# Attention phase: three-deep PSUM rings for the score and exponential passes, smaller shifted units, an earlier PV schedule, and one 8-bank PSUM tensor

A Trainium2 kernel in raw Bass, reviewed for correctness before it was run.

## The reference

~~~python
import numpy as np
import jax
import jax.numpy as jnp
def _softmax(x, axis=-1):
    return jax.nn.softmax(x, axis=axis)
def _gelu(x):
    return jax.nn.gelu(x, approximate=True)
def _silu(x):
    return jax.nn.silu(x)
def _sigmoid(x):
    return jax.nn.sigmoid(x)
def _layernorm(x, axis=-1, eps=1e-05):
    m = jnp.mean(x, axis=axis, keepdims=True)
    v = jnp.var(x, axis=axis, keepdims=True)
    return (x - m) / jnp.sqrt(v + eps)
def _scatter_add(tgt, idx, src, axis=0):
    return tgt.at[idx].add(src)
def _segment_sum(src, seg, n):
    return jax.ops.segment_sum(src, seg, n)
kernel_name = 'mk_seq_preln_d1_jaxref_r8_f7ae14'
def setup_inputs(seed: int=0):
    np.random.seed(seed)
    _w = jnp.asarray
    def _L0_attn_setup():
        import jax, jax.numpy as jnp
        import numpy as np
        DIM = 128
        HEADS = 16
        NEG = 10000000000.0
        def split_heads(v, heads):
            b, s, d = v.shape
            hd = d // heads
            v = v.reshape(b, s, hd, heads)
            return jnp.transpose(v, (0, 3, 1, 2))
        def merge_heads(v):
            b, h, s, hd = v.shape
            v = jnp.transpose(v, (0, 2, 3, 1))
            return v.reshape(b, s, h * hd)
        key = jax.random.key(seed)
        kx, kq, kk, kv, ko = jax.random.split(key, 5)
        x = jax.random.normal(kx, (2, 256, DIM), dtype=jnp.float32)
        qw = 0.05 * jax.random.normal(kq, (DIM, DIM), dtype=jnp.float32)
        kw = 0.05 * jax.random.normal(kk, (DIM, DIM), dtype=jnp.float32)
        vw = 0.05 * jax.random.normal(kv, (DIM, DIM), dtype=jnp.float32)
        ow = 0.05 * jax.random.normal(ko, (DIM, DIM), dtype=jnp.float32)
        return {'x': x, 'qw': qw, 'kw': kw, 'vw': vw, 'ow': ow}
    _L0_attn_in = _L0_attn_setup()
    def _L0_ffn_setup():
        import jax, jax.numpy as jnp
        import numpy as np
        D_MODEL, D_FF, N_EXPERTS, TOP_K = (128, 512, 8, 2)
        B, S = (2, 256)
        key = jax.random.key(seed)
        ks = jax.random.split(key, 7)
        scale = 0.02
        return {'x': jax.random.normal(ks[0], (B, S, D_MODEL), dtype=jnp.float32), 'W1': jax.random.normal(ks[1], (N_EXPERTS, D_MODEL, D_FF), dtype=jnp.float32) * scale, 'b1': jnp.zeros((N_EXPERTS, D_FF), dtype=jnp.float32), 'W2': jax.random.normal(ks[2], (N_EXPERTS, D_FF, D_MODEL), dtype=jnp.float32) * scale, 'b2': jnp.zeros((N_EXPERTS, D_MODEL), dtype=jnp.float32), 'Wg': jax.random.normal(ks[3], (D_MODEL, N_EXPERTS), dtype=jnp.float32) * scale, 'bg': jnp.zeros((N_EXPERTS,), dtype=jnp.float32)}
    _L0_ffn_in = _L0_ffn_setup()
    _d = {'L0_attn_x': _L0_attn_in['x'], 'L0_attn_qw': _L0_attn_in['qw'], 'L0_attn_kw': _L0_attn_in['kw'], 'L0_attn_vw': _L0_attn_in['vw'], 'L0_attn_ow': _L0_attn_in['ow'], 'L0_ffn_W1': _L0_ffn_in['W1'], 'L0_ffn_b1': _L0_ffn_in['b1'], 'L0_ffn_W2': _L0_ffn_in['W2'], 'L0_ffn_b2': _L0_ffn_in['b2'], 'L0_ffn_Wg': _L0_ffn_in['Wg'], 'L0_ffn_bg': _L0_ffn_in['bg']}
    _x0 = _d['L0_attn_x']
    _d['L0_attn_x'] = jax.random.normal(jax.random.fold_in(jax.random.key(seed), 1), (4, 512, 128), dtype=_x0.dtype)
    del _x0
    return _d
def reference(L0_attn_x, L0_attn_qw, L0_attn_kw, L0_attn_vw, L0_attn_ow, L0_ffn_W1, L0_ffn_b1, L0_ffn_W2, L0_ffn_b2, L0_ffn_Wg, L0_ffn_bg):
    def _L0_attn_ref(x, qw, kw, vw, ow):
        import jax, jax.numpy as jnp
        import numpy as np
        DIM = 128
        HEADS = 16
        NEG = 10000000000.0
        def split_heads(v, heads):
            b, s, d = v.shape
            hd = d // heads
            v = v.reshape(b, s, hd, heads)
            return jnp.transpose(v, (0, 3, 1, 2))
        def merge_heads(v):
            b, h, s, hd = v.shape
            v = jnp.transpose(v, (0, 2, 3, 1))
            return v.reshape(b, s, h * hd)
        b, s, d = x.shape
        Q = split_heads(x @ qw, HEADS)
        K = split_heads(x @ kw, HEADS)
        V = split_heads(x @ vw, HEADS)
        score = jnp.einsum('bhqd,bhkd->bhqk', Q, K) / jnp.sqrt(jnp.float32(d))
        causal = jnp.tril(jnp.ones((1, 1, s, s), dtype=score.dtype))
        score = score - NEG * (1.0 - causal)
        weights = jax.nn.softmax(score, axis=-1)
        attn = jnp.einsum('bhqk,bhkd->bhqd', weights, V)
        return merge_heads(attn) @ ow
    def _L0_ffn_ref(x, W1, b1, W2, b2, Wg, bg):
        import jax, jax.numpy as jnp
        import numpy as np
        D_MODEL, D_FF, N_EXPERTS, TOP_K = (128, 512, 8, 2)
        B, S = (2, 256)
        Bx, Sx, d = x.shape
        E = W1.shape[0]
        logits = jnp.einsum('bsd,de->bse', x, Wg) + bg
        topk_scores, topk_idx = jax.lax.top_k(logits, TOP_K)
        topk_scores = jax.nn.softmax(topk_scores, axis=-1)
        tokens = x.reshape(-1, d)
        idx_flat = topk_idx.reshape(-1, TOP_K)
        sc_flat = topk_scores.reshape(-1, TOP_K)
        comb = (jax.nn.one_hot(idx_flat, E, dtype=x.dtype) * sc_flat[..., None]).sum(axis=1)
        h = jnp.einsum('td,edf->etf', tokens, W1) + b1[:, None, :]
        even = (jnp.arange(E) % 2 == 0)[:, None, None]
        a = jnp.where(even, jax.nn.gelu(h, approximate=False), jax.nn.silu(h))
        y = jnp.einsum('etf,efd->etd', a, W2) + b2[:, None, :]
        out = jnp.einsum('te,etd->td', comb, y)
        return out.reshape(Bx, Sx, d)
    x = L0_attn_x
    x = x + _L0_attn_ref(_layernorm(x, axis=-1), L0_attn_qw, L0_attn_kw, L0_attn_vw, L0_attn_ow)
    x = x + _L0_ffn_ref(_layernorm(x, axis=-1), L0_ffn_W1, L0_ffn_b1, L0_ffn_W2, L0_ffn_b2, L0_ffn_Wg, L0_ffn_bg)
    return x
_drawn_inputs = setup_inputs
def setup_inputs(seed=0):
    import zlib
    import numpy as np
    out = dict(_drawn_inputs(seed))
    spreads = {'L0_ffn_b1': (0.0, 0.461), 'L0_ffn_b2': (0.0, 0.1), 'L0_ffn_bg': (0.0, 0.1)}
    factors = {'L0_attn_qw': 8.0, 'L0_attn_kw': 8.0}
    for name, (base, spread) in spreads.items():
        noise = np.random.default_rng([zlib.crc32(name.encode()), seed]).standard_normal(out[name].shape)
        drawn = base * np.exp(spread * noise) if base else spread * noise
        out[name] = jnp.asarray(drawn.astype(out[name].dtype))
    for name, factor in factors.items():
        out[name] = (out[name] * factor).astype(out[name].dtype)
    return out
~~~

## The kernel before

This version passed the check below.

~~~python
from contextlib import ExitStack
import concourse.bass as bass
from concourse import mybir
F32 = mybir.dt.float32
F32R = mybir.dt.float32r
BF16 = mybir.dt.bfloat16
ALU = mybir.AluOpType
ACT = mybir.ActivationFunctionType
AX_X = mybir.AxisListType.X
P = 128
BATCHES, SEQ = 4, 512
TILES = SEQ // P
HEADS, HD = 16, 8
R = 4
GROUPS = HEADS // R
STEPS = BATCHES * GROUPS
EXPERTS, FF = 8, 512
FT = FF // P
SCALE = float(P) ** -0.5
EPS = 1e-5
MASKED = -1e30
LAG = 3
UNITS = BATCHES * FT
PT_WIDTH = [SEQ - P * j for j in range(TILES)]
PT_AT = [R * sum(PT_WIDTH[:j]) for j in range(TILES)]
PT_SIZE = R * sum(PT_WIDTH)
SHIFTED = [(0, (0, 1)), (0, (2, 3)), (1, (0, 1)), (1, (2, 3)), (2, (0, 1, 2, 3)), (3, (0, 1, 2, 3))]
NSH = len(SHIFTED)
LAST_UNIT = {0: 1, 1: 3, 2: 4, 3: 5}
SCORES = [(r, t) for r in range(R) for t in range(TILES)]
NSC = len(SCORES)
SHIFTED_SLOT = {0: 0, 3: 1, 5: 2, 8: 3, 11: 4, 13: 5}
PV_SLOT = {2: 0, 6: 1, 10: 2, 12: 3}
FIRST_STEP, END_STEP = -4, 4 * (BATCHES - 1) + 8
def batch_at(n, offset):
    b, rest = divmod(n - offset, GROUPS)
    return b if rest == 0 and 0 <= b < BATCHES else None
def plan(n):
    valid = lambda k: 0 <= k < STEPS
    events = []
    def per_batch(name, offset):
        b = batch_at(n, offset)
        if b is not None:
            events.append((name, b, None))
    per_batch("ln2_normalise", 6)
    per_batch("ln1_stats", -4)
    if valid(n + 1):
        events.append(("max_transpose", n + 1, None))
    for slot in range(NSC):
        if valid(n + 2):
            events.append(("scores", n + 2, slot))
        if valid(n) and slot in SHIFTED_SLOT:
            events.append(("shifted", n, SHIFTED_SLOT[slot]))
        if valid(n - 1) and slot in PV_SLOT:
            events.append(("pv", n - 1, PV_SLOT[slot]))
        if slot == 1:
            per_batch("q_project", -3)
            per_batch("x2_transpose", 6)
        if slot == 3:
            per_batch("k_project", -3)
        if slot == 4 and valid(n - 2):
            events.append(("out_transpose", n - 2, None))
        if slot == 6:
            per_batch("ln1_normalise", -4)
        if slot == 8:
            per_batch("attn_transpose", 5)
        if slot == 9:
            per_batch("gate", 6)
        if slot == 13:
            per_batch("gate_finish", 6)
        if slot == 11:
            per_batch("weight_transpose", 7)
        if slot == 14:
            per_batch("v_project", 0)
            per_batch("project", 5)
        if slot == 15:
            per_batch("x_transpose", -4)
    return events
PLAN = [e for n in range(FIRST_STEP, END_STEP) for e in plan(n)]
SHARED = ("max_transpose", "q_project", "k_project", "x2_transpose", "out_transpose", "attn_transpose",
          "gate", "weight_transpose", "v_project", "project", "x_transpose")
SHARED_USE = {(e[0], e[1]): i for i, e in enumerate([e for e in PLAN if e[0] in SHARED])}
def build(nc, x, qw, kw, vw, ow, W1, b1, W2, b2, Wg, bg, out):
    with ExitStack() as ctx:
        def sb(name, shape, dt=F32):
            return ctx.enter_context(nc.sbuf_tensor(name, shape, dt))
        def sem(name):
            return ctx.enter_context(nc.semaphore(name))
        q_planes = nc.dram_tensor("q_planes", (2, HEADS, 4, HD, SEQ), F32, kind="Internal").ap()
        k_planes = nc.dram_tensor("k_planes", (2, HEADS, 4, HD, SEQ), F32, kind="Internal").ap()
        weight_rows = nc.dram_tensor("weight_rows", (BATCHES, EXPERTS, SEQ), F32, kind="Internal").ap()
        ident = sb("ident", [P, P])
        causal = sb("causal", [P, SEQ])
        minus_half = sb("minus_half", [P, TILES])
        rank = sb("rank", [P, EXPERTS])
        plane_const = sb("plane_const", [P, 2, SEQ])
        qw_s, kw_s, vw_s, ow_s = (sb(n, [P, P]) for n in ("qw_s", "kw_s", "vw_s", "ow_s"))
        wg_s = sb("wg_s", [P, EXPERTS])
        bg_s = sb("bg_s", [P, EXPERTS])
        xs = sb("xs", [P, BATCHES, TILES, P])
        stats = sb("stats", [P, TILES, 6])
        moments = sb("moments", [P, TILES, 2])
        var_eps = sb("var_eps", [P, TILES])
        rstd = sb("rstd", [P, TILES])
        xn = sb("xn", [P, TILES, P])
        xn_t = sb("xn_t", [P, SEQ])
        q_hi, q_lo, k_hi, k_lo = (sb(n, [P, SEQ], F32R) for n in ("q_hi", "q_lo", "k_hi", "k_lo"))
        q_stack = sb("q_stack", [P, GROUPS, R, SEQ], F32R)
        k_stack = sb("k_stack", [P, GROUPS, SEQ], F32R)
        v_ones = sb("v_ones", [P, TILES, HEADS, 32])
        row_max = sb("row_max", [P, 2, R * TILES])
        neg_max = sb("neg_max", [R * TILES, 2, P], F32R)
        scratch = sb("scratch", [P, 4, SEQ], BF16)
        p_t = sb("p_t", [P, 2, PT_SIZE])
        pv_s = sb("pv_s", [P, 2, SEQ])
        rsum = sb("rsum", [P, TILES, R])
        attn = sb("attn", [P, TILES, P])
        attn_t = sb("attn_t", [P, SEQ])
        x2n = sb("x2n", [P, TILES, P])
        x2n_t = sb("x2n_t", [P, SEQ])
        x_hi = sb("x_hi", [P, BATCHES, SEQ], F32R)
        x_lo = sb("x_lo", [P, BATCHES, SEQ], F32R)
        gate_f = sb("gate_f", [P, 8, TILES, EXPERTS])
        gate_s = sb("gate_s", [P, 9, TILES])
        weights = sb("weights", [P, EXPERTS, TILES])
        weights_t = sb("weights_t", [EXPERTS * TILES, P])
        w1_in = sb("w1_in", [P, 2, FF])
        w2_in = sb("w2_in", [P, 2, FT, P])
        w1_hi, w1_lo = (sb(n, [P, 2, FF], F32R) for n in ("w1_hi", "w1_lo"))
        w2_hi, w2_lo = (sb(n, [P, 2, FT, P], F32R) for n in ("w2_hi", "w2_lo"))
        b1_s = sb("b1_s", [P, 2, FT])
        b2_s = sb("b2_s", [P, 2])
        y_w = sb("y_w", [P, SEQ])
        acc = sb("acc", [P, BATCHES, SEQ])
        act_f = p_t[:, 0, 0:FT * SEQ].rearrange("p (f t) -> p f t", f=FT)
        weight_bc = p_t[:, 1, 0:2 * BATCHES * SEQ].rearrange("p (e t) -> p e t", e=2)
        act_hi = k_stack
        act_lo = q_stack[:, 0]
        bank_01 = ctx.enter_context(nc.psum_tensor("bank_01", [P, 2, SEQ], F32))
        bank_25 = ctx.enter_context(nc.psum_tensor("bank_25", [P, 4, SEQ], F32))
        bank_67 = ctx.enter_context(nc.psum_tensor("bank_67", [P, 2, SEQ], F32))
        ps_scores, ps_shifted = bank_01, bank_25
        ps_pv, ps_shared = bank_67[:, 0], bank_67[:, 1]
        ps_y, ps_h, ps_final = bank_01, bank_25, bank_67
        x0_loaded, x_loaded = sem("x0_loaded"), sem("x_loaded")
        w_loaded = sem("w_loaded")
        ident_ready, causal_ready, consts_ready = sem("ident_ready"), sem("causal_ready"), sem("consts_ready")
        stacks_cleared, v_cleared = sem("stacks_cleared"), sem("v_cleared")
        planes_cleared = sem("planes_cleared")
        dve_chain, pool_chain = sem("dve_chain"), sem("pool_chain")
        var_ready, rstd_ready = sem("var_ready"), sem("rstd_ready")
        xn_ready = sem("xn_ready")
        q_hi_ready, k_hi_ready = sem("q_hi_ready"), sem("k_hi_ready")
        planes_written = sem("planes_written")
        stack_loaded = [sem("stack_loaded_even"), sem("stack_loaded_odd")]
        max_loaded = [sem("max_loaded_even"), sem("max_loaded_odd")]
        scores_ready, max_done = sem("scores_ready"), sem("max_done")
        shared_filled, shared_drained = sem("shared_filled"), sem("shared_drained")
        shifted_ready, exp_done, causal_done = sem("shifted_ready"), sem("exp_done"), sem("causal_done")
        pv_done, pv_saved = sem("pv_done"), sem("pv_saved")
        x2n_ready, x2_split = sem("x2n_ready"), sem("x2_split")
        gap_ready, gap_exp = sem("gap_ready"), sem("gap_exp")
        weights_ready, weights_written = sem("weights_ready"), sem("weights_written")
        w12_loaded = [sem("w12_loaded_even"), sem("w12_loaded_odd")]
        aux_loaded = [sem("aux_loaded_even"), sem("aux_loaded_odd")]
        w12_split = sem("w12_split")
        h_ready = sem("h_ready")
        act_done = sem("act_done")
        lo_done = sem("lo_done")
        unit_done = sem("unit_done")
        y_free = sem("y_free")
        acc_done = sem("acc_done")
        final_ready, out_ready, out_stored = sem("final_ready"), sem("out_ready"), sem("out_stored")
        filled = lambda stage, n: SHARED_USE[stage, n] + 1
        drained = filled
        x_tiles = x.rearrange("b (t p) d -> p b t d", p=P)
        out_tiles = out.rearrange("b (t p) d -> p b t d", p=P)
        expert_of = lambda k: 2 * k if k < EXPERTS // 2 else 2 * (k - EXPERTS // 2) + 1
        block = ctx.enter_context(nc.Block())
        @block.sync
        def _(sp):
            sp.dma_start(xs[:, 0], x_tiles[:, 0]).then_inc(x0_loaded, 16)
            for dst, src in ((qw_s, qw), (kw_s, kw), (vw_s, vw), (ow_s, ow), (wg_s, Wg)):
                sp.dma_start(dst[:, :], src).then_inc(w_loaded, 16)
            sp.dma_start(bg_s[:, :], bg.rearrange("(a e) -> a e", a=1).to_broadcast([P, EXPERTS])).then_inc(w_loaded, 16)
            sp.wait_ge(consts_ready, 1)
            for par in range(2):
                for planes, c in ((q_planes, 0), (k_planes, 1)):
                    sp.dma_start(planes[par].rearrange("h c i t -> c h (i t)")[3],
                                 plane_const[:, c]).then_inc(planes_cleared, 16)
            sp.dma_start(xs[:, 1:], x_tiles[:, 1:]).then_inc(x_loaded, 16)
            def load_expert(k):
                e, slot = expert_of(k), k % 2
                if k >= 2:
                    sp.wait_ge(acc_done, 1 + BATCHES * (k - 1))
                sp.dma_start(w1_in[:, slot], W1[e]).then_inc(w12_loaded[slot], 16)
                sp.dma_start(w2_in[:, slot], W2[e].rearrange("(f p) d -> p f d", p=P)).then_inc(w12_loaded[slot], 16)
            def load_expert_aux(k):
                e, slot = expert_of(k), k % 2
                sp.dma_start(b1_s[:, slot], b1[e]).then_inc(aux_loaded[slot], 16)
                sp.dma_start(b2_s[:, slot:slot + 1], b2[e]).then_inc(aux_loaded[slot], 16)
                src = weight_rows[:, e]
                dst = weight_bc[:, slot].rearrange("p (b t) -> p b t", b=BATCHES)
                for b in range(BATCHES):
                    sp.dma_start(dst[:, b], src[b:b + 1].to_broadcast([P, SEQ])).then_inc(aux_loaded[slot], 16)
            def load_stacks(n):
                b, g = divmod(n, GROUPS)
                if n == 0:
                    sp.wait_ge(planes_cleared, 16 * 4)
                if n < GROUPS:
                    sp.wait_ge(stacks_cleared, n + 1)
                if g == 0:
                    sp.wait_ge(planes_written, 16 * 6 * (b + 1))
                if n >= GROUPS:
                    sp.wait_ge(shifted_ready, NSH * (n - GROUPS + 1))
                for r in range(R):
                    sp.dma_start(q_stack[32 * r:32 * r + 32, g, r].bitcast(F32),
                                 q_planes[b % 2][R * g + r].rearrange("c i t -> (c i) t"))\
                        .then_inc(stack_loaded[n % 2], 16)
                sp.dma_start(k_stack[:, g].bitcast(F32),
                             k_planes[b % 2][R * g:R * g + R].rearrange("r c i t -> (r c i) t"))\
                    .then_inc(stack_loaded[n % 2], 16)
            load_expert(0)
            load_expert(1)
            for stage, n, i in PLAN:
                if stage == "max_transpose":
                    sp.wait_ge(shared_drained, drained(stage, n))
                    for r in range(R):
                        row = 32 * r + 3 * HD
                        sp.dma_start(q_stack[row:row + 1, n % GROUPS, r].bitcast(F32),
                                     neg_max[r * TILES:(r + 1) * TILES, n % 2].bitcast(F32))\
                            .then_inc(max_loaded[n % 2], 16)
                if stage == "k_project":
                    b, par = n, n % 2
                    if b >= 2:
                        sp.wait_ge(stack_loaded[0], 16 * (R + 1) * 2 * (b - 1))
                        sp.wait_ge(stack_loaded[1], 16 * (R + 1) * 2 * (b - 1))
                    sp.wait_ge(shared_drained, drained("q_project", b))
                    q_dst = q_planes[par].rearrange("h c i t -> c h (i t)")
                    k_dst = k_planes[par].rearrange("h c i t -> c h (i t)")
                    for dst, src in ((q_dst[0], q_hi), (q_dst[1], q_hi), (q_dst[2], q_lo)):
                        sp.dma_start(dst, src[:, :].bitcast(F32)).then_inc(planes_written, 16)
                    sp.wait_ge(shared_drained, drained("k_project", b))
                    for dst, src in ((k_dst[0], k_hi), (k_dst[1], k_lo), (k_dst[2], k_hi)):
                        sp.dma_start(dst, src[:, :].bitcast(F32)).then_inc(planes_written, 16)
                    if b == 0:
                        load_stacks(0)
                if (stage, i) == ("scores", 5) and n + 1 < STEPS:
                    load_stacks(n + 1)
                if stage == "weight_transpose":
                    sp.wait_ge(shared_drained, drained(stage, n))
                    sp.dma_start(weight_rows[n].rearrange("e (q t) -> (e q) t", q=TILES), weights_t[:, :])\
                        .then_inc(weights_written, 16)
            sp.wait_ge(weights_written, 16 * BATCHES)
            sp.wait_ge(pv_done, STEPS)
            for k in range(EXPERTS):
                if k >= 2:
                    load_expert(k)
                load_expert_aux(k)
            for b in range(BATCHES):
                sp.wait_ge(out_ready, b + 1)
                sp.dma_start(out_tiles[:, b], xs[:, b]).then_inc(out_stored, 16)
            sp.wait_ge(out_stored, 16 * BATCHES)
        @block.tensor
        def _(pe):
            def shared(stage, n):
                if SHARED_USE[stage, n]:
                    pe.wait_ge(shared_drained, SHARED_USE[stage, n])
            pe.wait_ge(ident_ready, 1)
            for stage, n, i in PLAN:
                if stage == "scores":
                    r, t = SCORES[i]
                    unit = NSC * n + i
                    if i == 0:
                        pe.wait_ge(stack_loaded[n % 2], 16 * (R + 1) * (n // 2 + 1))
                    if unit >= 2:
                        pe.wait_ge(max_done, unit - 1)
                    width = max(P * (t + 1), 2 * P)
                    nc.tensor.matmul(ps_scores[:, unit % 2, 0:width],
                                     q_stack[:, n % GROUPS, r, t * P:(t + 1) * P],
                                     k_stack[:, n % GROUPS, 0:width], start=True, stop=True)\
                        .then_inc(scores_ready, 1)
                elif stage == "max_transpose":
                    shared(stage, n)
                    pe.wait_ge(max_done, NSC * (n + 1))
                    nc.tensor.transpose(ps_shared[0:R * TILES, 0:P], row_max[:, n % 2], ident[:, :])\
                        .then_inc(shared_filled, 1)
                elif stage == "shifted":
                    j, heads = SHIFTED[i]
                    unit = NSH * n + i
                    if i == 0:
                        pe.wait_ge(max_loaded[n % 2], 16 * R * (n // 2 + 1))
                    if unit >= 2:
                        pe.wait_ge(exp_done, unit - 1)
                    q0 = min(P * j, SEQ - 2 * P)
                    per_bank = len(heads) // 2
                    for at, r in enumerate(heads):
                        bank, col = 2 * (unit % 2) + at // per_bank, (at % per_bank) * (SEQ - q0)
                        last = nc.tensor.matmul(ps_shifted[:, bank, col:col + SEQ - q0],
                                                k_stack[:, n % GROUPS, j * P:(j + 1) * P],
                                                q_stack[:, n % GROUPS, r, q0:SEQ], start=True, stop=True,
                                                skip_group_check=True)
                    last.then_inc(shifted_ready, 1)
                elif stage == "pv":
                    j = i
                    pe.wait_ge(causal_done, TILES * n + j + 1)
                    if j == 0:
                        pe.wait_ge(shared_drained, drained("v_project", n // GROUPS))
                        if n:
                            pe.wait_ge(pv_saved, n)
                    for r in range(R):
                        at = PT_AT[j] + r * PT_WIDTH[j]
                        last = nc.tensor.matmul(ps_pv[32 * r:32 * r + 32, j * P:SEQ],
                                                v_ones[:, j, R * (n % GROUPS) + r],
                                                p_t[:, n % 2, at:at + PT_WIDTH[j]],
                                                start=(j == 0), stop=(j == TILES - 1), skip_group_check=True)
                    if j == TILES - 1:
                        last.then_inc(pv_done, 1)
                elif stage == "out_transpose":
                    shared(stage, n)
                    pe.wait_ge(pv_saved, n + 1)
                    for t in range(TILES):
                        last = nc.tensor.transpose(ps_shared[:, t * P:(t + 1) * P],
                                                   pv_s[:, n % 2, t * P:(t + 1) * P], ident[:, :])
                    last.then_inc(shared_filled, 1)
                elif stage in ("x_transpose", "attn_transpose", "x2_transpose"):
                    shared(stage, n)
                    ready, count, src = {"x_transpose": (xn_ready, n + 1, xn),
                                         "attn_transpose": (shared_drained, SHARED_USE[stage, n], attn),
                                         "x2_transpose": (x2n_ready, n + 1, x2n)}[stage]
                    pe.wait_ge(ready, count)
                    for t in range(TILES):
                        last = nc.tensor.transpose(ps_shared[:, t * P:(t + 1) * P], src[:, t], ident[:, :])
                    last.then_inc(shared_filled, 1)
                elif stage in ("q_project", "k_project"):
                    shared(stage, n)
                    if n == 0:
                        pe.wait_ge(w_loaded, 16 * 6)
                    w = qw_s if stage == "q_project" else kw_s
                    nc.tensor.matmul(ps_shared, w[:, :], xn_t[:, :], start=True, stop=True)\
                        .then_inc(shared_filled, 1)
                elif stage == "v_project":
                    shared(stage, n)
                    for t in range(TILES):
                        last = nc.tensor.matmul(ps_shared[:, t * P:(t + 1) * P], xn_t[:, t * P:(t + 1) * P],
                                                vw_s[:, :], start=True, stop=True, skip_group_check=True)
                    last.then_inc(shared_filled, 1)
                elif stage == "project":
                    shared(stage, n)
                    for t in range(TILES):
                        last = nc.tensor.matmul(ps_shared[:, t * P:(t + 1) * P], attn_t[:, t * P:(t + 1) * P],
                                                ow_s[:, :], start=True, stop=True, skip_group_check=True)
                    last.then_inc(shared_filled, 1)
                elif stage == "gate":
                    shared(stage, n)
                    for t in range(TILES):
                        last = nc.tensor.matmul(ps_shared[:, t * EXPERTS:(t + 1) * EXPERTS],
                                                x2n_t[:, t * P:(t + 1) * P], wg_s[:, :],
                                                start=True, stop=True, skip_group_check=True)
                    last.then_inc(shared_filled, 1)
                elif stage == "weight_transpose":
                    shared(stage, n)
                    pe.wait_ge(weights_ready, n + 1)
                    nc.tensor.transpose(ps_shared[0:EXPERTS * TILES, 0:P],
                                        weights[:, :, :].rearrange("p e t -> p (e t)"), ident[:, :])\
                        .then_inc(shared_filled, 1)
            def up(local, pair):
                unit = UNITS * 2 * pair + local
                k2, b, f = (local // UNITS) % 2, (local // FT) % BATCHES, local % FT
                if local % UNITS == 0:
                    pe.wait_ge(w12_split, 2 * pair + local // UNITS + 1)
                pe.wait_ge(act_done, 2 * unit + 2)
                cols = slice(f * P, (f + 1) * P)
                for i, (w, xx) in enumerate(((w1_hi, x_hi), (w1_hi, x_lo), (w1_lo, x_hi))):
                    last = nc.tensor.matmul(ps_h[:, f], w[:, k2, cols], xx[:, b], start=(i == 0), stop=(i == 2))
                last.then_inc(h_ready, 1)
            def down(local, pair):
                unit = UNITS * 2 * pair + local
                k2, b, f = local // UNITS, (local // FT) % BATCHES, local % FT
                pe.wait_ge(lo_done, unit + 1)
                if f == 0:
                    pe.wait_ge(y_free, 2 * BATCHES * pair + local // FT + 1)
                for i, (w, aa) in enumerate(((w2_hi, act_hi), (w2_hi, act_lo), (w2_lo, act_hi))):
                    last = nc.tensor.matmul(ps_y[:, (local // FT) % 2], w[:, k2, f], aa[:, f],
                                            start=(f == 0 and i == 0), stop=(f == FT - 1 and i == 2))
                last.then_inc(unit_done, 1)
            pe.wait_ge(x2_split, BATCHES)
            pe.wait_ge(exp_done, NSH * STEPS)
            pe.sem_inc(unit_done, FT)
            for local in range(LAG):
                up(local, 0)
            with pe.Fori(0, EXPERTS // 2 - 1) as pair:
                for local in range(2 * UNITS):
                    down(local, pair)
                    up(local + LAG, pair)
            for local in range(2 * UNITS):
                down(local, EXPERTS // 2 - 1)
                if local + LAG < 2 * UNITS:
                    up(local + LAG, EXPERTS // 2 - 1)
            for b in range(BATCHES):
                pe.wait_ge(acc_done, 1 + (EXPERTS - 1) * BATCHES + b + 1)
                if b >= 2:
                    pe.wait_ge(out_ready, b - 1)
                for t in range(TILES):
                    last = nc.tensor.transpose(ps_final[:, b % 2, t * P:(t + 1) * P],
                                               acc[:, b, t * P:(t + 1) * P], ident[:, :])
                last.then_inc(final_ready, 1)
        @block.scalar
        def _(act):
            def from_shared(stage, n, dst, src, signal=shared_drained, scale=1.0):
                act.wait_ge(shared_filled, filled(stage, n))
                nc.scalar.activation(dst, src, ACT.Copy, scale=scale).then_inc(signal, 1)
            for stage, n, i in PLAN:
                if stage == "max_transpose":
                    if n >= 2:
                        act.wait_ge(max_loaded[n % 2], 16 * R * (n // 2))
                    from_shared(stage, n, neg_max[:, n % 2], ps_shared[0:R * TILES, 0:P], scale=-1.0)
                elif stage == "shifted":
                    j, heads = SHIFTED[i]
                    unit = NSH * n + i
                    act.wait_ge(shifted_ready, unit + 1)
                    if i == 0 and n >= 2:
                        act.wait_ge(pv_done, n - 1)
                    width = PT_WIDTH[j]
                    at = PT_AT[j] + heads[0] * width
                    made = max(width, 2 * P)
                    banks = ps_shifted[:, 2 * (unit % 2):2 * (unit % 2) + 2]
                    if j < 2:
                        src = banks[:, :, 0:width]
                    else:
                        src = banks.rearrange("p k (h q) -> p (k h) q", q=made)[:, :, made - width:made]
                    nc.scalar.activation(
                        p_t[:, n % 2, at:at + len(heads) * width].rearrange("p (h q) -> p h q", q=width),
                        src, ACT.Exp, scale=SCALE).then_inc(exp_done, 1)
                elif stage == "pv" and i == TILES - 1:
                    act.wait_ge(pv_done, n + 1)
                    if n >= 2:
                        act.wait_ge(shared_filled, filled("out_transpose", n - 2))
                    nc.scalar.activation(pv_s[:, n % 2], ps_pv, ACT.Copy).then_inc(pv_saved, 1)
                elif stage == "x_transpose":
                    from_shared(stage, n, xn_t[:, :], ps_shared)
                elif stage == "q_project":
                    if n:
                        act.wait_ge(planes_written, 16 * 6 * n)
                    from_shared(stage, n, q_hi[:, :], ps_shared, q_hi_ready)
                elif stage == "k_project":
                    from_shared(stage, n, k_hi[:, :], ps_shared, k_hi_ready)
                elif stage == "v_project":
                    act.wait_ge(v_cleared, 2)
                    from_shared(stage, n, v_ones[:, :, :, 0:HD].rearrange("p t h i -> p t i h"),
                                ps_shared.rearrange("p (t i h) -> p t i h", t=TILES, i=HD))
                elif stage == "attn_transpose":
                    from_shared(stage, n, attn_t[:, :], ps_shared)
                elif stage == "x2_transpose":
                    if n:
                        act.wait_ge(x2_split, n)
                    from_shared(stage, n, x2n_t[:, :], ps_shared)
                elif stage == "gate":
                    act.wait_ge(gap_ready, n + 1)
                    nc.scalar.activation(gate_s[:, 5], gate_s[:, 4], ACT.Exp).then_inc(gap_exp, 1)
                elif stage == "weight_transpose":
                    if n:
                        act.wait_ge(weights_written, 16 * n)
                    from_shared(stage, n, weights_t[:, :], ps_shared[0:EXPERTS * TILES, 0:P])
            act.sem_inc(act_done, 2 * FT)
            for func, first in ((ACT.Gelu, 0), (ACT.Silu, EXPERTS // 4)):
                with act.Fori(first, first + EXPERTS // 4) as pair:
                    for local in range(2 * UNITS):
                        unit = UNITS * 2 * pair + local
                        slot, f = local // UNITS, local % FT
                        if local % UNITS == 0:
                            act.wait_ge(aux_loaded[slot], 16 * (2 + BATCHES) * (pair + 1))
                        act.wait_ge(h_ready, unit + 1)
                        act.wait_ge(unit_done, unit + 1)
                        for dst in (act_f, act_hi):
                            nc.scalar.activation(dst[:, f], ps_h[:, f], func, bias=b1_s[:, slot, f:f + 1])\
                                .then_inc(act_done, 1)
        @block.vector
        def _(dve):
            chain = [0]
            def link(ins):
                chain[0] += 1
                ins.then_inc(dve_chain, 1)
                dve.wait_ge(dve_chain, chain[0])
            nc.vector.memset(plane_const[:, 0], 0.0)
            nc.vector.memset(plane_const[:, 1], 1.0).then_inc(consts_ready, 1)
            def ln_stats(src):
                for t in range(TILES):
                    last = nc.vector.bn_stats(stats[:, t], src[:, t])
                link(last)
                for t in range(TILES):
                    last = nc.vector.bn_aggr(moments[:, t], stats[:, t])
                link(last)
                nc.vector.tensor_scalar(var_eps[:, :], moments[:, :, 1], EPS, None, ALU.add).then_inc(var_ready, 1)
            def ln_normalise(dst, src, ready, count):
                dve.wait_ge(rstd_ready, count)
                for t in range(TILES):
                    last = nc.vector.tensor_scalar(dst[:, t], src[:, t], moments[:, t, 0:1], rstd[:, t:t + 1],
                                                   ALU.subtract, ALU.mult)
                last.then_inc(ready, 1)
            per_expert = lambda s: s.unsqueeze(2).to_broadcast([P, TILES, EXPERTS])
            per_tile = lambda s: s[:, :].unsqueeze(1).to_broadcast([P, TILES, EXPERTS])
            def first_largest(values, top, chosen, equal, ranked, best):
                link(nc.vector.tensor_reduce(top, values, AX_X, ALU.max))
                link(nc.vector.tensor_tensor(equal, values, per_expert(top), ALU.is_equal))
                link(nc.vector.tensor_tensor(ranked, equal, per_tile(rank), ALU.mult))
                link(nc.vector.tensor_reduce(best, ranked, AX_X, ALU.max))
                link(nc.vector.tensor_tensor(chosen, ranked, per_expert(best), ALU.is_equal))
            logits, equal, ranked, first, others, second, part_1, part_2 = (gate_f[:, i] for i in range(8))
            top_1, best, top_2, _, gap, gap_e, total, share_1, share_2 = (gate_s[:, i] for i in range(9))
            normalised = 0
            for stage, n, i in PLAN:
                if stage == "ln1_stats":
                    dve.wait_ge(x_loaded, 16) if n else dve.wait_ge(x0_loaded, 16)
                    ln_stats(xs[:, n])
                elif stage == "ln1_normalise":
                    normalised += 1
                    if n:
                        dve.wait_ge(shared_filled, filled("x_transpose", n - 1))
                    ln_normalise(xn, xs[:, n], xn_ready, normalised)
                elif stage == "ln2_normalise":
                    normalised += 1
                    if n:
                        dve.wait_ge(shared_filled, filled("x2_transpose", n - 1))
                    ln_normalise(x2n, xs[:, n], x2n_ready, normalised)
                elif stage == "scores":
                    r, t = SCORES[i]
                    unit = NSC * n + i
                    if i == 0:
                        dve.wait_ge(causal_ready, 1)
                        if n >= 2:
                            dve.wait_ge(shared_filled, filled("max_transpose", n - 2))
                    dve.wait_ge(scores_ready, unit + 1)
                    if unit >= 4:
                        dve.wait_ge(max_done, unit - 3)
                    width = P * (t + 1)
                    col = r * TILES + t
                    nc.vector.tensor_tensor_reduce(
                        out=scratch[:, unit % 4, 0:width], in0=ps_scores[:, unit % 2, 0:width],
                        in1=causal[:, SEQ - width:SEQ], scale=1.0, scalar=MASKED, op0=ALU.add, op1=ALU.max,
                        accum_out=row_max[:, n % 2, col:col + 1]).then_inc(max_done, 1)
                elif stage in ("q_project", "k_project"):
                    hi, lo, ready = (q_hi, q_lo, q_hi_ready) if stage == "q_project" else (k_hi, k_lo, k_hi_ready)
                    dve.wait_ge(ready, n + 1)
                    nc.vector.tensor_tensor(lo[:, :], ps_shared, hi[:, :].bitcast(F32), ALU.subtract)\
                        .then_inc(shared_drained, 1)
                elif stage == "out_transpose":
                    dve.wait_ge(shared_filled, filled(stage, n))
                    b, g = divmod(n, GROUPS)
                    if g == 0 and b:
                        dve.wait_ge(shared_filled, filled("attn_transpose", b - 1))
                    heads = ps_shared.rearrange("p (t r c) -> p t r c", t=TILES, c=32)
                    link(nc.vector.reciprocal(rsum[:, :, :], heads[:, :, :, HD]))
                    nc.vector.tensor_tensor(
                        attn[:, :, :].rearrange("p t (i g r) -> p t g r i", i=HD, g=GROUPS)[:, :, g],
                        heads[:, :, :, 0:HD], rsum[:, :, :].unsqueeze(3).to_broadcast([P, TILES, R, HD]),
                        ALU.mult).then_inc(shared_drained, 1)
                elif stage == "project":
                    dve.wait_ge(shared_filled, filled(stage, n))
                    flat = xs[:, n].rearrange("p t d -> p (t d)")
                    nc.vector.tensor_tensor(flat, ps_shared, flat, ALU.add).then_inc(shared_drained, 1)
                    dve.wait_ge(shared_drained, drained(stage, n))
                    ln_stats(xs[:, n])
                elif stage == "gate":
                    dve.wait_ge(shared_filled, filled(stage, n))
                    if n:
                        dve.wait_ge(weights_ready, n)
                    else:
                        dve.wait_ge(w_loaded, 16 * 6)
                    nc.vector.tensor_tensor(
                        logits, ps_shared[:, 0:TILES * EXPERTS].rearrange("p (t e) -> p t e", t=TILES),
                        per_tile(bg_s), ALU.add).then_inc(shared_drained, 1)
                    dve.wait_ge(shared_drained, drained(stage, n))
                    first_largest(logits, top_1, first, equal, ranked, best)
                    link(nc.vector.scalar_tensor_tensor(out=others, in0=first, scalar=MASKED, in1=logits,
                                                        op0=ALU.mult, op1=ALU.add))
                    first_largest(others, top_2, second, equal, ranked, best)
                    nc.vector.tensor_tensor(gap, top_2, top_1, ALU.subtract).then_inc(gap_ready, 1)
                elif stage == "gate_finish":
                    dve.wait_ge(gap_exp, n + 1)
                    link(nc.vector.tensor_scalar(total, gap_e, 1.0, None, ALU.add))
                    link(nc.vector.reciprocal(share_1, total))
                    link(nc.vector.tensor_tensor(share_2, gap_e, share_1, ALU.mult))
                    link(nc.vector.tensor_tensor(part_1, first, per_expert(share_1), ALU.mult))
                    link(nc.vector.tensor_tensor(part_2, second, per_expert(share_2), ALU.mult))
                    if n:
                        dve.wait_ge(shared_filled, filled("weight_transpose", n - 1))
                    nc.vector.tensor_tensor(weights[:, :, :].rearrange("p e t -> p t e"), part_1, part_2, ALU.add)\
                        .then_inc(weights_ready, 1)
            def split_lo(local, pair):
                f = local % FT
                dve.wait_ge(act_done, 2 * (2 * UNITS * pair + local + 1) + 2 * FT)
                nc.vector.tensor_tensor(act_lo[:, f], act_f[:, f], act_hi[:, f].bitcast(F32), ALU.subtract)\
                    .then_inc(lo_done, 1)
            def add_expert(q, pair):
                slot, b = q // BATCHES, q % BATCHES
                done = 2 * BATCHES * pair + q
                if q % BATCHES == 0:
                    dve.wait_ge(aux_loaded[slot], 16 * (2 + BATCHES) * (pair + 1))
                dve.wait_ge(unit_done, FT * (done + 1) + FT)
                dve.wait_ge(acc_done, done + 1)
                nc.vector.scalar_tensor_tensor(
                    out=y_w[:, :], in0=ps_y[:, q % 2], scalar=b2_s[:, slot:slot + 1],
                    in1=weight_bc[:, slot, b * SEQ:(b + 1) * SEQ], op0=ALU.add, op1=ALU.mult).then_inc(y_free, 1)
                dve.wait_ge(y_free, done + 1 + 2)
                nc.vector.tensor_tensor(acc[:, b], acc[:, b], y_w[:, :], ALU.add).then_inc(acc_done, 1)
            def expert_pair(pair, last):
                for q in range(2 * BATCHES):
                    for local in range(FT * q + 1, FT * (q + 1) + 1):
                        if not (last and local == 2 * UNITS):
                            split_lo(local, pair)
                    add_expert(q, pair)
            dve.sem_inc(y_free, 2)
            split_lo(0, 0)
            with dve.Fori(0, EXPERTS // 2 - 1) as pair:
                expert_pair(pair, False)
            expert_pair(EXPERTS // 2 - 1, True)
            for b in range(BATCHES):
                dve.wait_ge(final_ready, b + 1)
                flat = xs[:, b].rearrange("p t d -> p (t d)")
                nc.vector.tensor_tensor(flat, ps_final[:, b % 2], flat, ALU.add).then_inc(out_ready, 1)
        @block.gpsimd
        def _(pool):
            chain = [0]
            def link(ins):
                chain[0] += 1
                ins.then_inc(pool_chain, 1)
                pool.wait_ge(pool_chain, chain[0])
            link(nc.gpsimd.memset(minus_half[:, :], -0.5))
            link(nc.gpsimd.memset(ident[:, :], 0.0))
            nc.gpsimd.affine_select(out=ident[:, :], in_=ident[:, :], compare_op=ALU.not_equal, fill=1.0, base=0,
                                    pattern=[[-1, P]], channel_multiplier=1).then_inc(ident_ready, 1)
            link(nc.gpsimd.memset(causal[:, :], 0.0))
            tail = causal[:, SEQ - P:SEQ]
            nc.gpsimd.affine_select(out=tail, in_=tail, compare_op=ALU.is_ge, fill=MASKED, base=0,
                                    pattern=[[-1, P]], channel_multiplier=1).then_inc(causal_ready, 1)
            for g in range(GROUPS):
                nc.gpsimd.memset(q_stack[:, g].bitcast(F32), 0.0).then_inc(stacks_cleared, 1)
            nc.gpsimd.memset(v_ones[:, :, :, :], 0.0).then_inc(v_cleared, 1)
            pool.wait_ge(v_cleared, 1)
            nc.gpsimd.memset(v_ones[:, :, :, HD:HD + 1], 1.0).then_inc(v_cleared, 1)
            nc.gpsimd.iota(rank[:, :], [[-1, EXPERTS]], base=EXPERTS, channel_multiplier=0,
                           allow_small_or_imprecise_dtypes=True)
            nc.gpsimd.memset(acc[:, :, :], 0.0).then_inc(acc_done, 1)
            def split(src, hi, lo, signal):
                link(nc.gpsimd.tensor_scalar(hi, src, 1.0, 1.0, ALU.mult, ALU.mult))
                ins = nc.gpsimd.tensor_tensor(lo, src, hi.bitcast(F32), ALU.subtract)
                if signal is not None:
                    ins.then_inc(signal, 1)
            def split_expert(k):
                slot = k % 2
                pool.wait_ge(w12_loaded[slot], 16 * 2 * (k // 2 + 1))
                split(w1_in[:, slot], w1_hi[:, slot], w1_lo[:, slot], None)
                flat = lambda w: w[:, slot].rearrange("p f d -> p (f d)")
                split(flat(w2_in), flat(w2_hi), flat(w2_lo), w12_split)
            ln = 0
            for stage, n, i in PLAN:
                if stage in ("ln1_stats", "project"):
                    ln += 1
                    pool.wait_ge(var_ready, ln)
                    nc.gpsimd.tensor_tensor(rstd[:, :], var_eps[:, :], minus_half[:, :], ALU.pow)\
                        .then_inc(rstd_ready, 1)
                elif stage == "shifted":
                    j, heads = SHIFTED[i]
                    if LAST_UNIT[j] == i:
                        pool.wait_ge(exp_done, NSH * n + i + 1)
                        diag = p_t[:, n % 2, PT_AT[j]:PT_AT[j] + R * PT_WIDTH[j]].rearrange(
                            "p (h q) -> p h q", h=R)[:, :, 0:P]
                        nc.gpsimd.affine_select(out=diag, in_=diag, compare_op=ALU.is_ge, fill=0.0, base=0,
                                                pattern=[[0, R], [1, P]], channel_multiplier=-1)\
                            .then_inc(causal_done, 1)
                elif stage == "x2_transpose":
                    pool.wait_ge(shared_drained, drained(stage, n))
                    split(x2n_t[:, :], x_hi[:, n], x_lo[:, n], x2_split)
                    if n < 2:
                        split_expert(n)
            for k in range(2, EXPERTS):
                split_expert(k)
def kernel(L0_attn_x, L0_attn_qw, L0_attn_kw, L0_attn_vw, L0_attn_ow,
           L0_ffn_W1, L0_ffn_b1, L0_ffn_W2, L0_ffn_b2, L0_ffn_Wg, L0_ffn_bg):
    import numpy as np
    import concourse.bacc as bacc
    from concourse.bass_utils import run_bass_kernel_spmd
    by_head = lambda w: np.asarray(w).reshape(P, HD, HEADS).transpose(0, 2, 1).reshape(P, P)
    arrays = {
        "x": L0_attn_x, "qw": by_head(L0_attn_qw), "kw": by_head(L0_attn_kw), "vw": L0_attn_vw, "ow": L0_attn_ow,
        "W1": L0_ffn_W1,
        "b1": np.asarray(L0_ffn_b1).reshape(EXPERTS, FT, P).transpose(0, 2, 1),
        "W2": L0_ffn_W2,
        "b2": np.asarray(L0_ffn_b2).reshape(EXPERTS, P, 1),
        "Wg": L0_ffn_Wg, "bg": L0_ffn_bg,
    }
    arrays = {name: np.ascontiguousarray(a) for name, a in arrays.items()}
    nc = bacc.Bacc("TRN2", target_bir_lowering=False, num_devices=1)
    args = [nc.dram_tensor(name, a.shape, F32, kind="ExternalInput").ap() for name, a in arrays.items()]
    out = nc.dram_tensor("out", (BATCHES, SEQ, P), F32, kind="ExternalOutput").ap()
    build(nc, *args, out)
    result = run_bass_kernel_spmd(nc, [arrays], core_ids=[0])
    return result.results[0]["out"]
~~~

## The change

The change regroups PSUM so that the score pass and the shifted (exponential) pass each own a ring of three banks instead of two single banks and two double banks. The shifted work is cut into twelve one-bank units per step, so the tensor engine can run two units ahead of the scalar engine. The PV matmuls move to earlier slots, so that PV results are saved sooner. The expert phase reuses the same eight banks through new slices of one tensor.

~~~diff
--- before.py
+++ after.py
@@ -23,15 +23,16 @@
 UNITS = BATCHES * FT
 PT_WIDTH = [SEQ - P * j for j in range(TILES)]
 PT_AT = [R * sum(PT_WIDTH[:j]) for j in range(TILES)]
 PT_SIZE = R * sum(PT_WIDTH)
-SHIFTED = [(0, (0, 1)), (0, (2, 3)), (1, (0, 1)), (1, (2, 3)), (2, (0, 1, 2, 3)), (3, (0, 1, 2, 3))]
+SHIFTED = [(j, (r,)) for j in (0, 1) for r in range(R)] + [(j, pair) for j in (2, 3) for pair in ((0, 1), (2, 3))]
 NSH = len(SHIFTED)
-LAST_UNIT = {0: 1, 1: 3, 2: 4, 3: 5}
+LAST_UNIT = {3: 0, 7: 1, 9: 2, 11: 3}
+RING = 3
 SCORES = [(r, t) for r in range(R) for t in range(TILES)]
 NSC = len(SCORES)
-SHIFTED_SLOT = {0: 0, 3: 1, 5: 2, 8: 3, 11: 4, 13: 5}
-PV_SLOT = {2: 0, 6: 1, 10: 2, 12: 3}
+SHIFTED_SLOT = {0: 0, 1: 1, 2: 2, 4: 3, 5: 4, 6: 5, 8: 6, 9: 7, 10: 8, 12: 9, 13: 10, 14: 11}
+PV_SLOT = {1: 0, 3: 1, 5: 2, 7: 3}
 FIRST_STEP, END_STEP = -4, 4 * (BATCHES - 1) + 8
 def batch_at(n, offset):
     b, rest = divmod(n - offset, GROUPS)
     return b if rest == 0 and 0 <= b < BATCHES else None
@@ -103,8 +104,9 @@
         var_eps = sb("var_eps", [P, TILES])
         rstd = sb("rstd", [P, TILES])
         xn = sb("xn", [P, TILES, P])
         xn_t = sb("xn_t", [P, SEQ])
+        qk_f = sb("qk_f", [P, 2, SEQ])
         q_hi, q_lo, k_hi, k_lo = (sb(n, [P, SEQ], F32R) for n in ("q_hi", "q_lo", "k_hi", "k_lo"))
         q_stack = sb("q_stack", [P, GROUPS, R, SEQ], F32R)
         k_stack = sb("k_stack", [P, GROUPS, SEQ], F32R)
         v_ones = sb("v_ones", [P, TILES, HEADS, 32])
@@ -135,14 +137,12 @@
         act_f = p_t[:, 0, 0:FT * SEQ].rearrange("p (f t) -> p f t", f=FT)
         weight_bc = p_t[:, 1, 0:2 * BATCHES * SEQ].rearrange("p (e t) -> p e t", e=2)
         act_hi = k_stack
         act_lo = q_stack[:, 0]
-        bank_01 = ctx.enter_context(nc.psum_tensor("bank_01", [P, 2, SEQ], F32))
-        bank_25 = ctx.enter_context(nc.psum_tensor("bank_25", [P, 4, SEQ], F32))
-        bank_67 = ctx.enter_context(nc.psum_tensor("bank_67", [P, 2, SEQ], F32))
-        ps_scores, ps_shifted = bank_01, bank_25
-        ps_pv, ps_shared = bank_67[:, 0], bank_67[:, 1]
-        ps_y, ps_h, ps_final = bank_01, bank_25, bank_67
+        banks = ctx.enter_context(nc.psum_tensor("banks", [P, 8, SEQ], F32))
+        ps_scores, ps_shifted = banks[:, 0:RING], banks[:, RING:2 * RING]
+        ps_pv, ps_shared = banks[:, 6], banks[:, 7]
+        ps_y, ps_h, ps_final = banks[:, 0:2], banks[:, 2:2 + FT], banks[:, 6:8]
         x0_loaded, x_loaded = sem("x0_loaded"), sem("x_loaded")
         w_loaded = sem("w_loaded")
         ident_ready, causal_ready, consts_ready = sem("ident_ready"), sem("causal_ready"), sem("consts_ready")
         stacks_cleared, v_cleared = sem("stacks_cleared"), sem("v_cleared")
@@ -272,12 +272,12 @@
                     r, t = SCORES[i]
                     unit = NSC * n + i
                     if i == 0:
                         pe.wait_ge(stack_loaded[n % 2], 16 * (R + 1) * (n // 2 + 1))
-                    if unit >= 2:
-                        pe.wait_ge(max_done, unit - 1)
+                    if unit >= RING:
+                        pe.wait_ge(max_done, unit + 1 - RING)
                     width = max(P * (t + 1), 2 * P)
-                    nc.tensor.matmul(ps_scores[:, unit % 2, 0:width],
+                    nc.tensor.matmul(ps_scores[:, unit % RING, 0:width],
                                      q_stack[:, n % GROUPS, r, t * P:(t + 1) * P],
                                      k_stack[:, n % GROUPS, 0:width], start=True, stop=True)\
                         .then_inc(scores_ready, 1)
                 elif stage == "max_transpose":
@@ -289,15 +289,14 @@
                     j, heads = SHIFTED[i]
                     unit = NSH * n + i
                     if i == 0:
                         pe.wait_ge(max_loaded[n % 2], 16 * R * (n // 2 + 1))
-                    if unit >= 2:
-                        pe.wait_ge(exp_done, unit - 1)
+                    if unit >= RING:
+                        pe.wait_ge(exp_done, unit + 1 - RING)
                     q0 = min(P * j, SEQ - 2 * P)
-                    per_bank = len(heads) // 2
                     for at, r in enumerate(heads):
-                        bank, col = 2 * (unit % 2) + at // per_bank, (at % per_bank) * (SEQ - q0)
-                        last = nc.tensor.matmul(ps_shifted[:, bank, col:col + SEQ - q0],
+                        col = at * (SEQ - q0)
+                        last = nc.tensor.matmul(ps_shifted[:, unit % RING, col:col + SEQ - q0],
                                                 k_stack[:, n % GROUPS, j * P:(j + 1) * P],
                                                 q_stack[:, n % GROUPS, r, q0:SEQ], start=True, stop=True,
                                                 skip_group_check=True)
                     last.then_inc(shifted_ready, 1)
@@ -423,13 +422,10 @@
                         act.wait_ge(pv_done, n - 1)
                     width = PT_WIDTH[j]
                     at = PT_AT[j] + heads[0] * width
                     made = max(width, 2 * P)
-                    banks = ps_shifted[:, 2 * (unit % 2):2 * (unit % 2) + 2]
-                    if j < 2:
-                        src = banks[:, :, 0:width]
-                    else:
-                        src = banks.rearrange("p k (h q) -> p (k h) q", q=made)[:, :, made - width:made]
+                    src = ps_shifted[:, unit % RING, 0:len(heads) * made].rearrange(
+                        "p (h q) -> p h q", q=made)[:, :, made - width:made]
                     nc.scalar.activation(
                         p_t[:, n % 2, at:at + len(heads) * width].rearrange("p (h q) -> p h q", q=width),
                         src, ACT.Exp, scale=SCALE).then_inc(exp_done, 1)
                 elif stage == "pv" and i == TILES - 1:
@@ -535,9 +531,9 @@
                         dve.wait_ge(max_done, unit - 3)
                     width = P * (t + 1)
                     col = r * TILES + t
                     nc.vector.tensor_tensor_reduce(
-                        out=scratch[:, unit % 4, 0:width], in0=ps_scores[:, unit % 2, 0:width],
+                        out=scratch[:, unit % 4, 0:width], in0=ps_scores[:, unit % RING, 0:width],
                         in1=causal[:, SEQ - width:SEQ], scale=1.0, scalar=MASKED, op0=ALU.add, op1=ALU.max,
                         accum_out=row_max[:, n % 2, col:col + 1]).then_inc(max_done, 1)
                 elif stage in ("q_project", "k_project"):
                     hi, lo, ready = (q_hi, q_lo, q_hi_ready) if stage == "q_project" else (k_hi, k_lo, k_hi_ready)
@@ -661,9 +657,9 @@
                     nc.gpsimd.tensor_tensor(rstd[:, :], var_eps[:, :], minus_half[:, :], ALU.pow)\
                         .then_inc(rstd_ready, 1)
                 elif stage == "shifted":
                     j, heads = SHIFTED[i]
-                    if LAST_UNIT[j] == i:
+                    if i in LAST_UNIT:
                         pool.wait_ge(exp_done, NSH * n + i + 1)
                         diag = p_t[:, n % 2, PT_AT[j]:PT_AT[j] + R * PT_WIDTH[j]].rearrange(
                             "p (h q) -> p h q", h=R)[:, :, 0:P]
                         nc.gpsimd.affine_select(out=diag, in_=diag, compare_op=ALU.is_ge, fill=0.0, base=0,
~~~

## The check

The check is the build for the chip, then a run in the instruction-level simulator with its race detector on. The run must end, and the outputs must be finite and agree with the reference within bounds. The ways it can end:

A. it passes
B. a data race: two accesses to the same memory (SBUF, PSUM or DRAM) that nothing orders, a PSUM bank conflict among them
C. a semaphore race: a wait that different increments can meet, or an increment or clear that is not ordered with a wait and can change what the wait sees
D. deadlock or hang: instructions wait on each other for ever, whether the build finds the cycle, the simulator stops, or the run times out
E. NaN or inf turns up in an output or on the way
F. wrong values: finite, but they differ from the reference by more than the check allows
G. a read of memory that was never written or still holds another tile's data, or an access out of bounds
H. the build refuses the kernel: no space, an operand or instruction that the hardware rules do not allow, or a check of the builder such as low-precision accumulation
I. the chip stops the program with an error

## The review, before the run

**PSUM map.** `banks` is `[P, 8, SEQ]` F32, which is 16 KiB per partition and all of PSUM. Scores take banks 0–2, shifted 3–5, PV 6 and shared 7. Later `ps_y` takes 0–1, `ps_h` 2–5 and `ps_final` 6–7. The three old tensors also filled eight banks, so space is unchanged.

**Score ring.** Unit u overwrites the bank of u-3. PE waits `max_done >= unit + 1 - RING` = u-2, which is exactly the increment of unit u-3. DVE reads `unit % RING`, the same bank, after `scores_ready >= unit + 1`. The four-deep `scratch` wait is untouched.

**Shifted ring.** PE waits `exp_done >= unit + 1 - RING`, so the ACT read of u-3 is finished. Matmul columns start at `at * (SEQ - q0)` with widths 512, 384, 256, 256 for j = 0..3. ACT's `made` is 512, 384, 256, 256, the same numbers. Two heads at 256 fill exactly one bank. For j=3 the slice `made - width:made` is 128:256, which is queries 384–511. Every element that ACT reads was written. The second `start=True` in a bank clears written-bits, not data (the Trainium skill's PSUM page), and nothing accumulates there.

**Unit counts.** `SHIFTED` has 4+4+2+2 = 12 entries, and `SHIFTED_SLOT` has twelve slots mapping to 0..11 in order. `LAST_UNIT = {3:0, 7:1, 9:2, 11:3}` gives four `causal_done` increments per step, in j order. This matches PE's `TILES * n + j + 1`. Pool's `exp_done >= NSH*n+i+1` covers all heads of that j. `load_stacks` waits `NSH * (n - GROUPS + 1)`, and `shifted_ready` still rises once per unit. The final `exp_done` wait is 192, equal to 12×16.

**`p_t` reuse.** ACT's first unit of step n waits `pv_done >= n-1`, so PV of n-2 is over. That PV lies in plan step n-1, slots 1–7, which is earlier in the plan. Each PV waits on Pool, which waited on ACT, so its reads are ordered after both writers.

**PV schedule and deadlock.** Every engine walks the same `PLAN`, so each wait must point at an earlier or the same event.
- PV(n-1) needs causal results from step n-1, whose last unit is at slot 14 of the previous plan step.
- PV(4b) runs in plan 4b+1; `v_project(b)` is at plan 4b, slot 14.
- `out_transpose(n-2)` at slot 4 needs `pv_saved >= n-1`, produced at slot 7 of the previous step.
- ACT's PV save needs `out_transpose` of two heads-groups earlier, also in an earlier step.
- The overwrite of `v_ones` at slot 14 comes after PV(4b-1) at slots 1–7, and ACT waited on its `pv_done`.
- The order of the `SHARED` events is the same as before, so the `shared_drained` numbering holds.

**Least trusted place: bank 2.** It was a shifted bank and becomes the third score bank, yet `ps_h[:, 0]` still uses it. Before the expert phase PE explicitly waits only for `x2_split` and `exp_done`. DVE, not ACT, is now the last reader of bank 2. The gap is closed earlier in PE's own stream: `max_transpose` for step 15 waits `max_done >= NSC * (n + 1)` = 256, which is every score unit. The same wait covers `ps_y` in banks 0–1.

**Accumulation groups.** Expert groups in `ps_y` and `ps_h` now belong to one tensor and can be open together, but in different 2 KiB banks. The Trainium skill's PSUM page gives the zero region as one bank, so neither start clears the other. The earlier kernel also ran unskipped `q_project` groups beside an open PV group in `bank_67`.

**Space and shapes.** `qk_f` adds 4 KiB per partition and is never read. The SBUF sum is about 190 KiB, under the roughly 208 KiB usable figure on the Trainium skill's SBUF page. `ps_scores` and its companions are now access patterns rather than tensors; the code already indexes `act_lo` and `weight_bc` that way. No use of the old bank names or of the local `banks` remains.

**Numerics.** The same matmuls, exponentials and scales run, only partitioned differently.

A 93%, B 2%, C 1%, D 1%, E 0.5%, F 1%, G 0.5%, H 1%, I 0%.

Forecast: A.

## The result

The version passed the check.

## Which parts matter

Each of these was run through the same check:

- the change without its part at lines 139 to 279 (from `bank_01 = ctx.enter_context(nc.psum_tensor("bank_01", [P, 2, SEQ], F32`) of the kernel before: was refused by the build ("IndexError: index 2 for dimension 1 is out of range [0, 2) for [128, 2, 512]. Note bass does not support negative indexing. /   line 695, in kernel: build(nc, *args, out) /   line 476, in build: @block.vector")
- the change without its part at lines 293 to 299 (from `if unit >= 2:`) of the kernel before: was refused by the build ("ZeroDivisionError: integer division or modulo by zero /   line 694, in kernel: build(nc, *args, out) /   line 264, in build: @block.tensor")

## Why

The version passed the build, the simulator run and the race detector. The reasons below come from the code. The two part-removed runs decide only the points named for them.

**Score ring.** Unit u writes bank `unit % RING`, last used by unit u-3. PE first executes `pe.wait_ge(max_done, unit + 1 - RING)`, which is u-2, the count once unit u-3 has been reduced. DVE indexes the same ring. The wait must be no weaker than the depth requires. With a wait one count lower, PE could write a bank that DVE is still reading (not run). Keeping the old `unit - 1` would be stricter and still correct (not run).

**Shifted ring.** PE's wait on `exp_done` has the same form. Each unit fits one bank: one head at 512 or 384 columns, or two heads at 256. ACT reads with the same `made`, and the slice `made - width:made` picks columns 128 to 255 for j=3, which are the last 128 queries.

**Unit counts.** Twelve units per step give 192 `exp_done` increments over 16 steps, matching `NSH * STEPS`. `LAST_UNIT = {3: 0, 7: 1, 9: 2, 11: 3}` names the last unit of each j. Pool's mask touches all four heads at once, so firing at unit 2 instead of 3 would race ACT's write of the fourth head (not run). Four `causal_done` increments per step, in order of j, match `TILES * n + j + 1`.

**Earlier PV.** In plan step n, PV works on step n-1. The last shifted unit of that step sits in slot 14 of the plan step before, so every producer stands earlier in the shared `PLAN`. Within the attention phase the `p_t` half is reused only after `act.wait_ge(pv_done, n - 1)`. `v_ones` is rewritten at slot 14, after ACT has waited for the PV finished at slot 7. Bank 6 is protected by `pe.wait_ge(pv_saved, n)`.

**Bank 2 at the phase change.** It is now a score bank and later the first bank of `ps_h`. DVE is its last reader in the attention phase. The explicit wait `pe.wait_ge(exp_done, NSH * STEPS)` counts ACT's work, not DVE's reads. The order comes from the last `max_transpose`, where PE waits `max_done >= NSC * (n + 1)`, 256 for step 15. That covers every score unit.

**What the removals show.**
- Without lines 139 to 279, the old two-bank tensor returns while DVE still indexes `unit % RING`. The build stops with `index 2 for dimension 1 is out of range [0, 2) for [128, 2, 512]`.
- Without lines 293 to 299, `per_bank = len(heads) // 2` is 0 for a one-head unit. The build stops with `ZeroDivisionError: integer division or modulo by zero`.

The first ties the PSUM layout to the ring depth at the reader; the second ties PE's matmul addressing to the unit shape. Neither reached the simulator, so neither tests a wait count.

**Not settled.** No run of the changed kernel that reached the simulator varied a wait, `LAST_UNIT`, `PV_SLOT` or the unread `qk_f`. Nothing shown measures speed.

## On a chip

The Trainium skill's PSUM page says that two engines on one bank and quadrant at once raise an error on hardware rather than stall; by the code's waits no ring bank is shared in that way, but no chip run is shown. Whether the deeper rings save time on a chip also rests on nothing shown.

## The review in hindsight

The forecast was right. The deciding step was to test the re-dealt banks against the next phase: the review saw that bank 2 had changed its last reader from ACT to DVE. It then found the covering wait in the step-15 `max_transpose`, 256 counts of `max_done`.

One supporting remark is wrong. It says "The earlier kernel also ran unskipped `q_project` groups beside an open PV group in `bank_67`." In the earlier plan `q_project` stood at slot 1 and PV ran at slots 2, 6, 10 and 12, so no PV group was open there. It was `k_project`, at slot 3, that ran beside an open group.

With `PV_SLOT = {1: 0, 3: 1, 5: 2, 7: 3}`, `q_project` now comes after the first PV of its step, so that overlap is new. The two use different banks, 7 and 6, so the conclusion stands on the bank-wide zero region, and `k_project` is the precedent for it.

## What to carry to other kernels

When a PSUM ring changes depth, check three numbers together: the modulus at the writer, the modulus at every reader, and the reuse wait, which must be no lower than the count at which the unit one ring-length back has been drained. The two part-removed builds here failed because old and new shapes were mixed. When banks are dealt out anew, list each bank's last reader before every later phase and find the wait that covers that engine. The Trainium skill's PSUM page says collisions go by bank and quadrant, not by address.
